# A change to a kernel

A Trainium2 kernel in raw Bass. Each change is traced through the code before it is run; then its result is given, and at the end why.

## The inputs

The reference program's inputs, by name, type and shape:

~~~text
x: float32 [8, 512, 512]
ctx_1024: float32 [8, 120, 512]
mask_Bx1xSxS2_ik1: int32 [8, 1, 512, 120]
L0_xattn_wq: float32 [512, 512]
L0_xattn_bq: float32 [512]
L0_xattn_wk: float32 [512, 512]
L0_xattn_bk: float32 [512]
L0_xattn_wv: float32 [512, 512]
L0_xattn_bv: float32 [512]
L0_xattn_wo: float32 [512, 512]
L0_xattn_bo: float32 [512]
L0_ffn_w1: float32 [2048, 512]
L0_ffn_b1: float32 [2048]
L0_ffn_w2: float32 [512, 2048]
L0_ffn_b2: float32 [512]
~~~

## The kernel

This version passes the check below.

~~~python
from contextlib import ExitStack
import concourse.bass as bass
from concourse import mybir
ALU = mybir.AluOpType
ACT = mybir.ActivationFunctionType
F32 = mybir.dt.float32
F32R = mybir.dt.float32r
BF16 = mybir.dt.bfloat16
I32 = mybir.dt.int32
AX_X = mybir.AxisListType.X
P = 128
LN_EPS = 1e-5
RMS_EPS = 1e-5
QUANT_FLOOR = 1e-5
QMAX = 127.0
MASKED_SCORE = 1e-9
MAGIC = 12582912.0
def xattn_bitffn_kernel(nc, x, ctx_in, mask, wq, bq, wk, bk, wv, bv, wo, bo, w1, b1, w2, b2, out):
    NB, S, D = x.shape
    S2 = ctx_in.shape[1]
    F = w1.shape[0]
    HD = 32
    HG = P // HD
    G = D // P
    T = S // P
    KD = D // P
    KF = F // P
    U = G * T
    CH = 512
    FC = F // CH
    GK = HG * S2
    SCALE = float(HD) ** -0.5
    assert S == CH and D == CH and GK <= CH and T == G and FC == 4 and KF == 16
    with ExitStack() as stack:
        def sb(name, shape, dt=F32):
            return stack.enter_context(nc.sbuf_tensor(name, shape, dt))
        def psum(name, shape, dt=F32):
            return stack.enter_context(nc.psum_tensor(name, shape, dt))
        def sem(name):
            return stack.enter_context(nc.semaphore(name))
        ident = sb("ident", [P, P])
        ident_b = sb("ident_b", [P, P], BF16)
        neg_half = sb("neg_half", [P, T])
        masked_c = sb("masked_c", [P, 1])
        bq_col = sb("bq_col", [P, G])
        bk_col = sb("bk_col", [P, G])
        bv_col = sb("bv_col", [P, G])
        bo_row = sb("bo_row", [P, D])
        b1_row = sb("b1_row", [P, F])
        b2_row = sb("b2_row", [P, D])
        wq_h = sb("wq_h", [P, KD, D], F32R)
        wq_l = sb("wq_l", [P, KD, D], F32R)
        wo_h = sb("wo_h", [P, KD, D], F32R)
        wo_l = sb("wo_l", [P, KD, D], F32R)
        wk_s = sb("wk_s", [P, KD, D])
        wv_s = sb("wv_s", [P, KD, D])
        w1T = sb("w1T", [P, KD, F], BF16)
        w2T = sb("w2T", [P, KF, D], BF16)
        w_abs = sb("w_abs", [P, 2, 4])
        w_mean = sb("w_mean", [P, 2])
        w_inv = sb("w_inv", [P, 2])
        w_deq = sb("w_deq", [P, 2])
        hid = sb("hid", [P, 2, F])
        probT = sb("probT", [P, 2, HG, S])
        x2 = sb("x2", [P, T, D])
        xn = sb("xn", [P, T, D])
        xnT_h = sb("xnT_h", [P, KD, S], F32R)
        xnT_l = sb("xnT_l", [P, KD, S], F32R)
        kblk = sb("kblk", [P, G, HG, S2])
        v_s = sb("v_s", [S2, D])
        hidden_key = sb("hidden_key", [P, T, S2], I32)
        qT = sb("qT", [P, G, S])
        ctx_s = qT[0:S2, G - 1]
        prob = sb("prob", [P, 4, GK])
        ctxT = prob[:, 2].rearrange("p (k c) -> p k c", k=KD)
        oT_h = sb("oT_h", [P, G, S], F32R)
        oT_l = sb("oT_l", [P, G, S], F32R)
        nmax = sb("nmax", [P, 4, HG])
        psums = sb("psums", [P, 4, HG])
        pinv = sb("pinv", [P, 4, HG])
        neg_one = sb("neg_one", [P, HG])
        bn1 = sb("bn1", [P, T, 6])
        mv1 = sb("mv1", [P, T, 2])
        veps1 = sb("veps1", [P, T])
        rstd1 = sb("rstd1", [P, T])
        bn2 = sb("bn2", [P, T, 6])
        mv2 = sb("mv2", [P, T, 2])
        ln2 = sb("ln2", [P, 6, T])
        y = sb("y", [P, T, D])
        yq = sb("yq", [P, 4, T])
        y_deq = sb("y_deq", [P, T])
        q_x = sb("q_x", [P, T, D], BF16)
        q_xT = sb("q_xT", [P, KD, P], BF16)
        hs = sb("hs", [P, 7, T])
        h_deq = sb("h_deq", [P, T])
        q_h = sb("q_h", [P, F], BF16)
        q_hT = sb("q_hT", [P, KF, P], BF16)
        ones = q_hT[:, 0:2].rearrange("p k q -> p (k q)").bitcast(F32)
        ps_s = [psum(f"ps_s{i}", [P, CH]) for i in range(3)]
        ps_t = [psum(f"ps_t{i}", [P, CH]) for i in range(2)]
        ps_a = psum("ps_a", [P, CH])
        ps_f = [psum(f"ps_f{i}", [P, CH]) for i in range(2)]
        names = """wq_in wk_in wv_in wo_in piece0_in piece1_in wq_high wq_split wo_high wo_split bias_in bias_col_in x_loaded res_loaded ctx_loaded mask_loaded out0 out1 out2 out3
            consts_pool consts_dve waits_over bias_ready
            w_abs_done w_sum_full w_clipped w_magic wT_full wT_evac w_stats kblk_zero xT_low oT_low
            ln1_part ln1_stats ln1_veps ln1_rstd xn_ready xres_ready hidden_ready
            kv_full ctx_evac k_evac v_evac pt_full pt_evac qo_full qo_evac
            sc_full sc_masked sc_max exp_done inv_ready prob_ready
            wo_full x2_ready ln2_part ln2_stats ln2_math
            y_ready y_abs y_scales y_magic qx_ready x2b2_ready
            f_full f_evac gelu_done sq_done h_abs h_rms h_scales h_magic qh_ready""".split()
        s = {n: sem(n) for n in names}
        per = dict(x_loaded=16, res_loaded=16, ctx_loaded=16, mask_loaded=16, out0=16, out1=16, out2=16, out3=16,
                   ln1_part=T, ln1_stats=T, ln1_veps=1, ln1_rstd=1, xn_ready=T, xres_ready=T, hidden_ready=1,
                   kv_full=3, ctx_evac=1, k_evac=1, v_evac=1, pt_full=KD + U, pt_evac=KD + U, qo_full=2 * G, qo_evac=2 * G, xT_low=KD, oT_low=G,
                   sc_full=U, sc_masked=U, sc_max=U, exp_done=U, inv_ready=U, prob_ready=U,
                   wo_full=T, x2_ready=T, ln2_part=T, ln2_stats=T, ln2_math=7,
                   y_ready=T, y_abs=T, y_scales=6, y_magic=T, qx_ready=T, x2b2_ready=T,
                   f_full=8 * T, f_evac=8 * T, gelu_done=T, sq_done=T, h_abs=T, h_rms=2 * T, h_scales=4 * T,
                   h_magic=T, qh_ready=T)
        credit = dict(f_evac=2, qh_ready=2)
        def wait(eng, name, batch, k):
            v = batch * per[name] + (k + credit.get(name, 0))
            if not isinstance(v, int) or v > 0:
                eng.wait_ge(s[name], v)
        def wait_apart(eng, name, batch, k):
            v = batch * per[name] + (k + credit.get(name, 0))
            if isinstance(v, int):
                eng.wait_ge(s[name], v)
            else:
                eng.wait_ge(s[name], v).then_inc(s["waits_over"], 1)
        LAG = 3
        QO = [("q", 0), ("q", 1), ("q", 2), ("o", 0), ("q", 3), ("o", 1), ("o", 2), ("o", 3)]
        FU = []
        for t in range(T + 1):
            if t < T:
                FU += [("xT", t, 0)] + [("z", t, c) for c in range(FC)]
            if t > 0:
                FU += [("hT", t - 1, 0), ("hT", t - 1, 1), ("y", t - 1, 0)]
        x_v = x.rearrange("b (t p) d -> b p t d", p=P)
        w1_v = w1.rearrange("(j c p) d -> j p c d", p=P, c=KF // 4)
        w2_v = w2.rearrange("(j p) f -> j p f", p=P)
        WP = 4
        mask_v = mask.rearrange("b o (t p) k -> (b o) p t k", p=P)
        out_v = out.rearrange("b (t p) d -> b t p d", p=P)
        block = stack.enter_context(nc.Block())
        @block.sync
        def _(sp):
            sp.dma_start(xn[:], x_v[0]).then_inc(s["x_loaded"], 16)
            sp.dma_start(ctx_s, ctx_in[0]).then_inc(s["ctx_loaded"], 16)
            sp.dma_start(y[:], wq.rearrange("(k p) n -> p k n", p=P)).then_inc(s["wq_in"], 16)
            for v, dst in ((bq, bq_col), (bk, bk_col), (bv, bv_col)):
                sp.dma_start(dst[:], v.rearrange("(g p) -> p g", p=P), allow_slow_non_contiguous=True
                             ).then_inc(s["bias_col_in"], 16)
            for name, w, dst in (("wk_in", wk, wk_s), ("wv_in", wv, wv_s)):
                sp.dma_start(dst[:], w.rearrange("(k p) n -> p k n", p=P)).then_inc(s[name], 16)
            sp.dma_start(hidden_key[:], mask_v[0]).then_inc(s["mask_loaded"], 16)
            def load_piece(n):
                if 2 <= n < 2 * WP + 2:
                    sp.wait_ge(s["w_abs_done"], n - 1)
                elif n >= 2:
                    sp.wait_ge(s["wT_full"], 4 * (n - 2 * WP - 1))
                m, j = divmod(n % (2 * WP), WP)
                if m == 0:
                    dst, src = hid[:, n % 2].rearrange("p (c d) -> p c d", d=D), w1_v[j]
                else:
                    dst, src = hid[:, n % 2], w2_v[j]
                sp.dma_start(dst, src).then_inc(s[f"piece{n % 2}_in"], 16)
            load_piece(0)
            load_piece(1)
            sp.wait_ge(s["wq_split"], 1)
            sp.dma_start(y[:], wo.rearrange("(k p) n -> p k n", p=P)).then_inc(s["wo_in"], 16)
            for v, dst in ((bo, bo_row), (b1, b1_row), (b2, b2_row)):
                sp.dma_start(dst[:], v.rearrange("(a d) -> a d", a=1).to_broadcast([P, v.shape[0]])
                             ).then_inc(s["bias_in"], 16)
            sp.dma_start(x2[:], x_v[0]).then_inc(s["res_loaded"], 16)
            def prefetch(a):
                wait(sp, "pt_full", a, KD)
                sp.dma_start(xn[:], x_v[bass.ds(a + 1, 1)].rearrange("a p t d -> (a p) t d")
                             ).then_inc(s["x_loaded"], 16)
            def prefetch_ctx_and_mask(a):
                wait(sp, "sc_full", a, U)
                sp.dma_start(ctx_s, ctx_in[bass.ds(a + 1, 1)].rearrange("a k d -> (a k) d")
                             ).then_inc(s["ctx_loaded"], 16)
                wait(sp, "sc_masked", a, U)
                sp.dma_start(hidden_key[:], mask_v[bass.ds(a + 1, 1)].rearrange("a p t k -> (a p) t k")
                             ).then_inc(s["mask_loaded"], 16)
            def prefetch_residual(a):
                wait(sp, "x2b2_ready", a, T)
                sp.dma_start(x2[:], x_v[bass.ds(a + 1, 1)].rearrange("a p t d -> (a p) t d")
                             ).then_inc(s["res_loaded"], 16)
            def store(b, tiles):
                for t in tiles:
                    wait(sp, "f_evac", b, FU.index(("y", t, 0)) + 1)
                    sp.dma_start(out_v[bass.ds(b, 1), t].rearrange("a p d -> (a p) d"), y[:, t]
                                 ).then_inc(s[f"out{t}"], 16)
            for n in range(2, 2 * WP):
                load_piece(n)
            prefetch(0)
            for n in range(2 * WP, 4 * WP):
                load_piece(n)
            prefetch_ctx_and_mask(0)
            with sp.Fori(0, NB - 2) as b:
                prefetch_residual(b)
                prefetch(b + 1)
                store(b, range(T - 1))
                prefetch_ctx_and_mask(b + 1)
                store(b, (T - 1,))
            prefetch_residual(NB - 2)
            store(NB - 2, range(T))
            store(NB - 1, range(T))
            for t in range(T):
                wait(sp, f"out{t}", NB - 1, 16)
        @block.tensor
        def _(pe):
            def sum_weights():
                pe.wait_ge(s["w_abs_done"], 2 * WP)
                nc.tensor.matmul(ps_f[0][:, 0:2 * WP], ones, w_abs[:].rearrange("p m j -> p (m j)"),
                                 start=True, stop=True).then_inc(s["w_sum_full"], 1)
            def transpose_piece(n):
                m, j = divmod(n, WP)
                pe.wait_ge(s["w_magic"], n + 1)
                for q in range(4):
                    i = 4 * n + q
                    if i >= 2:
                        pe.wait_ge(s["wT_evac"], i - 1)
                    else:
                        pe.wait_ge(s["w_stats"], 1)
                    for c in range(4):
                        col = c * D + q * P if m == 0 else (4 * q + c) * P
                        last = nc.tensor.transpose(ps_f[i % 2][:, c * P:(c + 1) * P], hid[:, n % 2, col:col + P],
                                                   ident[:])
                    last.then_inc(s["wT_full"], 1)
            def product3(bank, k, kinds, last_k):
                for i, (a, b) in enumerate(kinds):
                    last = nc.tensor.matmul(bank, a, b, start=(k == 0 and i == 0), stop=(last_k and i == 2))
                return last
            def f_bank(b, use):
                n = FU.index(use)
                wait(pe, "f_evac", b, n - 1)
                return ps_f[n % 2]
            def ffn_xT(b, t):
                wait(pe, "qx_ready", b, t + 1)
                bank = f_bank(b, ("xT", t, 0))[:].bitcast(BF16)
                for k in range(KD):
                    last = nc.tensor.transpose(bank[:, k * P:(k + 1) * P], q_x[:, t, k * P:(k + 1) * P], ident_b[:])
                last.then_inc(s["f_full"], 1)
            def ffn_up(b, t):
                wait(pe, "f_evac", b, FU.index(("xT", t, 0)) + 1)
                for c in range(FC):
                    bank = f_bank(b, ("z", t, c))
                    for k in range(KD):
                        last = nc.tensor.matmul(bank[:], q_xT[:, k], w1T[:, k, c * CH:(c + 1) * CH],
                                                start=(k == 0), stop=(k == KD - 1))
                    last.then_inc(s["f_full"], 1)
            def ffn_hT(b, t):
                wait(pe, "qh_ready", b, t + 1)
                for j in range(2):
                    bank = f_bank(b, ("hT", t, j))[:].bitcast(BF16)
                    for i in range(8):
                        f = 8 * j + i
                        last = nc.tensor.transpose(bank[:, i * P:(i + 1) * P], q_h[:, f * P:(f + 1) * P],
                                                   ident_b[:])
                    last.then_inc(s["f_full"], 1)
            def ffn_down(b, t):
                wait(pe, "f_evac", b, FU.index(("hT", t, 1)) + 1)
                bank = f_bank(b, ("y", t, 0))
                for f in range(KF):
                    last = nc.tensor.matmul(bank[:], q_hT[:, f], w2T[:, f], start=(f == 0), stop=(f == KF - 1))
                last.then_inc(s["f_full"], 1)
            def ffn_piece(b, u):
                t, piece = divmod(u, 4)
                if piece == 0:
                    ffn_xT(b, t)
                elif piece == 1:
                    ffn_up(b, t)
                elif t > 0 and piece == 2:
                    ffn_hT(b, t - 1)
                elif t > 0:
                    ffn_down(b, t - 1)
            def a_bank_free(a, n):
                wait(pe, "qo_evac", a, n)
                what, g = QO[n - 1]
                if what == "o":
                    wait(pe, "oT_low", a if n >= 1 else a - 1, g + 1)
            def project_q(a, g):
                n = QO.index(("q", g))
                a_bank_free(a, n)
                if g == 0:
                    wait(pe, "xT_low", a, KD)
                for k in range(KD):
                    wh, wl = wq_h[:, k, g * P:(g + 1) * P], wq_l[:, k, g * P:(g + 1) * P]
                    last = product3(ps_a[:], k, ((wh, xnT_h[:, k]), (wh, xnT_l[:, k]), (wl, xnT_h[:, k])),
                                    k == KD - 1)
                last.then_inc(s["qo_full"], 1)
            def transpose_xn(a, blocks):
                wait(pe, "xn_ready", a, T)
                for k in blocks:
                    wait(pe, "pt_evac", a, k - 1)
                    if k >= 2:
                        wait(pe, "xT_low", a, k - 1)
                    for t in range(T):
                        last = nc.tensor.transpose(ps_t[k % 2][:, t * P:(t + 1) * P], xn[:, t, k * P:(k + 1) * P],
                                                   ident[:])
                    last.then_inc(s["pt_full"], 1)
            def before_units(a, first):
                wait(pe, "ctx_loaded", a, 16)
                wait(pe, "x2_ready", a - 1, 2)
                for k in range(KD):
                    last = nc.tensor.transpose(ps_s[2][:, k * S2:(k + 1) * S2], ctx_s[:, k * P:(k + 1) * P],
                                               ident[0:S2, 0:S2])
                last.then_inc(s["kv_full"], 1)
                if first:
                    pe.wait_ge(s["wq_split"], 1)
                project_q(a, 0)
                wait(pe, "ctx_evac", a, 1)
                wait(pe, "x2_ready", a - 1, T)
                if first:
                    pe.wait_ge(s["wk_in"], 16)
                    pe.wait_ge(s["wv_in"], 16)
                for g in range(G):
                    for k in range(KD):
                        last = nc.tensor.matmul(ps_s[0][:, g * S2:(g + 1) * S2], wk_s[:, k, g * P:(g + 1) * P],
                                                ctxT[:, k], start=(k == 0), stop=(k == KD - 1))
                last.then_inc(s["kv_full"], 1)
                for k in range(KD):
                    last = nc.tensor.matmul(ps_s[1][0:S2, :], ctxT[:, k], wv_s[:, k], start=(k == 0),
                                            stop=(k == KD - 1))
                last.then_inc(s["kv_full"], 1)
            def scores(a, u):
                g, t = divmod(u, T)
                if u == 0:
                    wait(pe, "k_evac", a, 1)
                elif u == 1:
                    wait(pe, "v_evac", a, 1)
                elif u >= 3:
                    wait(pe, "exp_done", a, u - 2)
                if t == 0:
                    wait(pe, "qo_evac", a, QO.index(("q", g)) + 1)
                nc.tensor.matmul(ps_s[u % 3][:, 0:GK], qT[:, g, t * P:(t + 1) * P], kblk[:, g],
                                 start=True, stop=True).then_inc(s["sc_full"], 1)
            def transpose_probs(a, u):
                n = KD + u
                wait(pe, "prob_ready", a, u + 1)
                wait(pe, "pt_evac", a, n - 1)
                if u < 2:
                    wait(pe, "xT_low", a, KD)
                for i in range(HG):
                    last = nc.tensor.transpose(ps_t[n % 2][0:S2, i * P:(i + 1) * P],
                                               prob[:, u % 4, i * S2:(i + 1) * S2], ident[:])
                last.then_inc(s["pt_full"], 1)
            def attend(a, g):
                n = QO.index(("o", g))
                a_bank_free(a, n)
                wait(pe, "pt_evac", a, KD + T * (g + 1))
                for i in range(HG):
                    h = g * HG + i
                    last = nc.tensor.matmul(ps_a[i * HD:(i + 1) * HD, :], v_s[:, h * HD:(h + 1) * HD],
                                            probT[0:S2, g % 2, i], start=True, stop=True)
                last.then_inc(s["qo_full"], 1)
            def project_out(a, tiles, first):
                if tiles[0] == 0:
                    wait(pe, "oT_low", a, G)
                    if first:
                        pe.wait_ge(s["wo_split"], 1)
                for t in tiles:
                    if t < 3:
                        wait(pe, "exp_done", a, U - 2 + t)
                    else:
                        wait(pe, "x2_ready", a, t - 2)
                    for k in range(KD):
                        oh, ol = oT_h[:, k, t * P:(t + 1) * P], oT_l[:, k, t * P:(t + 1) * P]
                        last = product3(ps_s[(t + 1) % 3][:], k, ((oh, wo_h[:, k]), (oh, wo_l[:, k]), (ol, wo_h[:, k])),
                                        k == KD - 1)
                    last.then_inc(s["wo_full"], 1)
            def step(b, attention=True, ffn=True, first=False, more=True):
                a = b + 1
                if attention:
                    before_units(a, first)
                for u in range(U):
                    g, t = divmod(u, T)
                    if attention:
                        scores(a, u)
                    if ffn:
                        ffn_piece(b, u)
                    if first and u == U // 2:
                        sum_weights()
                    if first and u > U // 2:
                        transpose_piece(u - U // 2 - 1)
                    if attention:
                        if t == 0 and g + 1 < G:
                            project_q(a, g + 1)
                        if t == 3 and g > 0:
                            attend(a, g - 1)
                        if u >= LAG:
                            transpose_probs(a, u - LAG)
                if first:
                    transpose_piece(2 * WP - 1)
                if attention:
                    for u in range(U - LAG, U):
                        transpose_probs(a, u)
                    if more:
                        transpose_xn(a + 1, (0, 1))
                    attend(a, G - 1)
                    if more:
                        transpose_xn(a + 1, (2, 3))
                if ffn:
                    ffn_hT(b, T - 1)
                if attention:
                    project_out(a, (0,), first)
                if ffn:
                    ffn_down(b, T - 1)
                if attention:
                    project_out(a, (1, 2, 3), first)
            pe.wait_ge(s["consts_pool"], 2)
            pe.wait_ge(s["consts_dve"], 1)
            transpose_xn(0, range(KD))
            step(-1, ffn=False, first=True)
            with pe.Fori(0, NB - 2) as b:
                step(b)
            step(NB - 2, more=False)
            step(NB - 1, attention=False)
        @block.scalar
        def _(act):
            def evac_pt(a, n):
                wait(act, "pt_full", a, n + 1)
                if n < KD:
                    nc.scalar.copy(xnT_h[:, n], ps_t[n % 2][:]).then_inc(s["pt_evac"], 1)
                else:
                    g, t = divmod(n - KD, T)
                    nc.scalar.copy(probT[0:S2, g % 2, :, t * P:(t + 1) * P],
                                   ps_t[n % 2][0:S2, :].rearrange("p (h q) -> p h q", h=HG)
                                   ).then_inc(s["pt_evac"], 1)
            def evac_qo(a, what, g):
                n = QO.index((what, g))
                wait(act, "qo_full", a, n + 1)
                if what == "q":
                    nc.scalar.activation(qT[:, g], ps_a[:], ACT.Identity, bias=bq_col[:, g:g + 1],
                                         scale=SCALE).then_inc(s["qo_evac"], 1)
                else:
                    nc.scalar.activation(oT_h[:, g], ps_a[:], ACT.Identity, bias=bv_col[:, g:g + 1]
                                         ).then_inc(s["qo_evac"], 1)
            def evac_ctx(a):
                wait(act, "kv_full", a, 1)
                nc.scalar.copy(ctxT, ps_s[2][:, 0:KD * S2].rearrange("p (k c) -> p k c", k=KD)
                               ).then_inc(s["ctx_evac"], 1)
            def evac_v(a):
                wait(act, "kv_full", a, 3)
                nc.scalar.copy(v_s[:], ps_s[1][0:S2, :]).then_inc(s["v_evac"], 1)
            def exps(a, u):
                wait(act, "sc_max", a, u + 1)
                for i in range(HG):
                    last = nc.scalar.activation(prob[:, u % 4, i * S2:(i + 1) * S2],
                                                ps_s[u % 3][:, i * S2:(i + 1) * S2], ACT.Exp,
                                                bias=nmax[:, u % 4, i:i + 1], accum_out=psums[:, u % 4, i:i + 1])
                last.then_inc(s["exp_done"], 1)
            def gelu(b, t):
                wait(act, "f_evac", b, FU.index(("z", t, FC - 1)) + 1)
                nc.scalar.activation(hid[:, t % 2], hid[:, t % 2], ACT.Gelu).then_inc(s["gelu_done"], 1)
            def square_h(b, t):
                wait(act, "gelu_done", b, t + 1)
                if t > 0:
                    wait(act, "f_full", b, FU.index(("hT", t - 1, 1)) + 1)
                nc.scalar.activation(q_h[:], hid[:, t % 2], ACT.Square, accum_out=hs[:, 0, t:t + 1]
                                     ).then_inc(s["sq_done"], 1)
            def sum_abs(n):
                act.wait_ge(s[f"piece{n % 2}_in"], 16 * (n // 2 + 1))
                if n:
                    act.wait_ge(s["w_abs_done"], n)
                m, j = divmod(n, WP)
                nc.scalar.activation(q_h[:], hid[:, n % 2], ACT.Abs, accum_out=w_abs[:, m, j:j + 1]
                                     ).then_inc(s["w_abs_done"], 1)
            def evac_piece(n):
                m, j = divmod(n, WP)
                for q in range(4):
                    i = 4 * n + q
                    act.wait_ge(s["wT_full"], i + 1)
                    if m == 0:
                        dst, src = w1T[:, q, j * CH:(j + 1) * CH], ps_f[i % 2][:]
                    else:
                        dst = w2T[:, 4 * q:4 * q + 4, j * P:(j + 1) * P]
                        src = ps_f[i % 2][:].rearrange("p (c d) -> p c d", c=4)
                    nc.scalar.activation(dst, src, ACT.Copy, bias=-MAGIC).then_inc(s["wT_evac"], 1)
            def step(b, attention=True, ffn=True, more=True, first=False):
                a = b + 1
                if attention:
                    evac_ctx(a)
                    evac_qo(a, "q", 0)
                    evac_v(a)
                for u in range(U):
                    g, t = divmod(u, T)
                    if attention:
                        exps(a, u)
                    if ffn and t == 2:
                        gelu(b, g)
                    if first and u < U // 2:
                        sum_abs(u)
                    if first and u == U // 2:
                        act.wait_ge(s["wo_in"], 16)
                        nc.scalar.copy(wo_h[:], y[:]).then_inc(s["wo_high"], 1)
                    if first and u > U // 2:
                        evac_piece(u - U // 2 - 1)
                    if attention and t == 3 and g > 0:
                        evac_qo(a, "o", g - 1)
                    if ffn and t == 3:
                        square_h(b, g)
                    if attention:
                        if t == 0 and g + 1 < G:
                            evac_qo(a, "q", g + 1)
                        if u >= LAG:
                            evac_pt(a, KD + u - LAG)
                if first:
                    evac_piece(2 * WP - 1)
                if attention:
                    for u in range(U - LAG, U):
                        evac_pt(a, KD + u)
                    if more:
                        evac_pt(a + 1, 0)
                        evac_pt(a + 1, 1)
                    evac_qo(a, "o", G - 1)
                    if more:
                        evac_pt(a + 1, 2)
                        evac_pt(a + 1, 3)
            for k in range(KD):
                evac_pt(0, k)
            act.wait_ge(s["wq_in"], 16)
            nc.scalar.copy(wq_h[:], y[:]).then_inc(s["wq_high"], 1)
            act.wait_ge(s["bias_ready"], 1)
            step(-1, ffn=False, first=True)
            with act.Fori(0, NB - 2) as b:
                step(b)
            step(NB - 2, more=False)
            step(NB - 1, attention=False)
        @block.vector
        def _(dve):
            v = nc.vector
            def weight_scales():
                dve.wait_ge(s["w_sum_full"], 1)
                v.tensor_reduce(out=w_mean[:], in_=ps_f[0][:, 0:2 * WP].rearrange("p (m j) -> p m j", m=2), op=ALU.add,
                                axis=AX_X).then_inc(s["w_stats"], 1)
                dve.wait_ge(s["w_stats"], 1)
                v.tensor_scalar(w_mean[:], w_mean[:], 1.0 / (D * F), QUANT_FLOOR, ALU.mult, ALU.max
                                ).then_inc(s["w_stats"], 1)
                dve.wait_ge(s["w_stats"], 2)
                v.reciprocal(w_inv[:], w_mean[:]).then_inc(s["w_stats"], 1)
                v.tensor_scalar(w_deq[:], w_mean[:], 1.0 / QMAX, None, ALU.mult).then_inc(s["w_stats"], 1)
                dve.wait_ge(s["w_stats"], 4)
            def quantize_piece(n):
                m = n // WP
                dve.wait_ge(s[f"piece{n % 2}_in"], 16 * (WP + n // 2 + 1))
                v.tensor_scalar(hid[:, n % 2], hid[:, n % 2], w_inv[:, m:m + 1], 1.0, ALU.mult, ALU.min
                                ).then_inc(s["w_clipped"], 1)
                dve.wait_ge(s["w_clipped"], n + 1)
                v.tensor_scalar(hid[:, n % 2], hid[:, n % 2], -1.0, MAGIC, ALU.max, ALU.add).then_inc(s["w_magic"], 1)
            def xT_low(a, k):
                wait(dve, "pt_evac", a, k + 1)
                v.tensor_tensor(xnT_l[:, k], ps_t[k % 2][:], xnT_h[:, k].bitcast(F32), ALU.subtract
                                ).then_inc(s["xT_low"], 1)
            def oT_low(a, g):
                n = QO.index(("o", g))
                wait(dve, "qo_evac", a, n + 1)
                v.scalar_tensor_tensor(oT_l[:, g], ps_a[:], bv_col[:, g:g + 1], oT_h[:, g].bitcast(F32),
                                       ALU.add, ALU.subtract).then_inc(s["oT_low"], 1)
            def ln1_stats(a, t):
                if t == 0:
                    wait(dve, "x_loaded", a, 16)
                v.bn_stats(out=bn1[:, t], in_=xn[:, t]).then_inc(s["ln1_part"], 1)
                wait_apart(dve, "ln1_part", a, t + 1)
                v.bn_aggr(out=mv1[:, t], in_=bn1[:, t]).then_inc(s["ln1_stats"], 1)
            def ln1_apply(a, t):
                wait(dve, "ln1_rstd", a, 1)
                v.tensor_scalar(xn[:, t], xn[:, t], mv1[:, t, 0:1], rstd1[:, t:t + 1], ALU.subtract, ALU.mult
                                ).then_inc(s["xn_ready"], 1)
            def hide(a):
                wait(dve, "mask_loaded", a, 16)
                v.tensor_scalar(hidden_key[:], hidden_key[:], 0.0, None, ALU.is_equal).then_inc(s["hidden_ready"], 1)
            def evac_k(a):
                wait(dve, "kv_full", a, 2)
                for i in range(HG):
                    r = slice(i * HD, (i + 1) * HD)
                    last = v.tensor_tensor(kblk[r, :, i], ps_s[0][r, 0:G * S2].rearrange("p (g c) -> p g c", g=G),
                                           bk_col[r].unsqueeze(2).to_broadcast([HD, G, S2]), ALU.add)
                last.then_inc(s["k_evac"], 1)
            def softmax_max(a, u):
                g, t = divmod(u, T)
                sc = ps_s[u % 3][:, 0:GK].rearrange("p (h c) -> p h c", h=HG)
                if u == 0:
                    wait(dve, "hidden_ready", a, 1)
                wait_apart(dve, "sc_full", a, u + 1)
                v.copy_predicated(sc, hidden_key[:, t].unsqueeze(1).to_broadcast([P, HG, S2]),
                                  masked_c[:].unsqueeze(2).to_broadcast([P, HG, S2])).then_inc(s["sc_masked"], 1)
                wait(dve, "sc_masked", a, u + 1)
                v.tensor_reduce(out=nmax[:, u % 4], in_=sc, op=ALU.max, axis=AX_X, negate=True
                                ).then_inc(s["sc_max"], 1)
            def residual(a, t):
                wait(dve, "wo_full", a, t + 1)
                wait(dve, "xres_ready", a, t + 1)
                v.tensor_tensor(x2[:, t], ps_s[(t + 1) % 3][:], x2[:, t], ALU.add).then_inc(s["x2_ready"], 1)
                wait(dve, "x2_ready", a, t + 1)
                v.bn_stats(out=bn2[:, t], in_=x2[:, t]).then_inc(s["ln2_part"], 1)
                wait_apart(dve, "ln2_part", a, t + 1)
                v.bn_aggr(out=mv2[:, t], in_=bn2[:, t]).then_inc(s["ln2_stats"], 1)
                wait(dve, f"out{t}", a - 1, 16)
                wait_apart(dve, "ln2_stats", a, t + 1)
                v.tensor_scalar(y[:, t], x2[:, t], mv2[:, t, 0:1], None, ALU.subtract).then_inc(s["y_ready"], 1)
                wait(dve, "y_ready", a, t + 1)
                v.tensor_reduce(out=yq[:, 0, t:t + 1], in_=y[:, t], op=ALU.max, axis=AX_X,
                                apply_absolute_value=True).then_inc(s["y_abs"], 1)
            def x_scales(b):
                wait(dve, "y_abs", b, T)
                wait(dve, "ln2_math", b, 7)
                v.tensor_tensor(yq[:, 1], yq[:, 0], ln2[:, 5], ALU.mult).then_inc(s["y_scales"], 1)
                wait(dve, "y_scales", b, 1)
                v.tensor_scalar(yq[:, 1], yq[:, 1], QUANT_FLOOR, None, ALU.max).then_inc(s["y_scales"], 1)
                wait(dve, "y_scales", b, 2)
                v.reciprocal(yq[:, 2], yq[:, 1]).then_inc(s["y_scales"], 1)
                v.tensor_scalar(y_deq[:], yq[:, 1], w_deq[:, 0:1], None, ALU.mult).then_inc(s["y_scales"], 1)
                wait(dve, "y_scales", b, 4)
                v.tensor_tensor(yq[:, 3], yq[:, 2], ln2[:, 5], ALU.mult).then_inc(s["y_scales"], 1)
                wait(dve, "y_scales", b, 5)
                v.tensor_scalar(yq[:, 3], yq[:, 3], QMAX, None, ALU.mult).then_inc(s["y_scales"], 1)
            def quantize_x(b, tiles):
                wait(dve, "y_scales", b, 6)
                for t in tiles:
                    v.tensor_scalar(y[:, t], y[:, t], yq[:, 3, t:t + 1], MAGIC, ALU.mult, ALU.add
                                    ).then_inc(s["y_magic"], 1)
            def f_bank(b, use):
                n = FU.index(use)
                wait(dve, "f_full", b, n + 1)
                return ps_f[n % 2]
            def evac_xT(b, t):
                bank = f_bank(b, ("xT", t, 0))[:].bitcast(BF16)
                v.tensor_copy(q_xT[:], bank[:, 0:KD * P].rearrange("p (k q) -> p k q", k=KD)
                              ).then_inc(s["f_evac"], 1)
            def evac_up(b, t):
                wait(dve, "qh_ready", b, t - 1)
                for c in range(FC):
                    bank = f_bank(b, ("z", t, c))
                    v.scalar_tensor_tensor(hid[:, t % 2, c * CH:(c + 1) * CH], bank[:], y_deq[:, t:t + 1],
                                           b1_row[:, c * CH:(c + 1) * CH], ALU.mult, ALU.add
                                           ).then_inc(s["f_evac"], 1)
            def abs_h(b, t):
                wait(dve, "gelu_done", b, t + 1)
                v.tensor_reduce(out=hs[:, 3, t:t + 1], in_=hid[:, t % 2], op=ALU.max, axis=AX_X,
                                apply_absolute_value=True).then_inc(s["h_abs"], 1)
            def quantize_h(b, t):
                wait(dve, "h_abs", b, t + 1)
                wait(dve, "h_rms", b, 2 * t + 2)
                v.tensor_scalar(hs[:, 4, t:t + 1], hs[:, 3, t:t + 1], hs[:, 2, t:t + 1], QUANT_FLOOR, ALU.mult, ALU.max
                                ).then_inc(s["h_scales"], 1)
                wait(dve, "h_scales", b, 4 * t + 1)
                v.reciprocal(hs[:, 5, t:t + 1], hs[:, 4, t:t + 1]).then_inc(s["h_scales"], 1)
                v.tensor_scalar(h_deq[:, t:t + 1], hs[:, 4, t:t + 1], w_deq[:, 1:2], None, ALU.mult
                                ).then_inc(s["h_scales"], 1)
                wait(dve, "h_scales", b, 4 * t + 3)
                v.tensor_scalar(hs[:, 6, t:t + 1], hs[:, 5, t:t + 1], hs[:, 2, t:t + 1], QMAX, ALU.mult, ALU.mult
                                ).then_inc(s["h_scales"], 1)
                wait(dve, "h_scales", b, 4 * t + 4)
                wait(dve, "sq_done", b, t + 1)
                v.tensor_scalar(hid[:, t % 2], hid[:, t % 2], hs[:, 6, t:t + 1], MAGIC, ALU.mult, ALU.add
                                ).then_inc(s["h_magic"], 1)
            def evac_hT(b, t):
                for j in range(2):
                    bank = f_bank(b, ("hT", t, j))[:].bitcast(BF16)
                    v.tensor_copy(q_hT[:, 8 * j:8 * j + 8], bank.rearrange("p (k q) -> p k q", k=8)
                                  ).then_inc(s["f_evac"], 1)
            def evac_down(b, t):
                bank = f_bank(b, ("y", t, 0))
                wait(dve, "x2b2_ready", b, t + 1)
                v.scalar_tensor_tensor(y[:, t], bank[:], h_deq[:, t:t + 1], y[:, t], ALU.mult, ALU.add
                                       ).then_inc(s["f_evac"], 1)
            def ffn_piece(b, u):
                t, piece = divmod(u, 4)
                if piece == 0:
                    evac_xT(b, t)
                    if t > 0:
                        quantize_h(b, t - 1)
                elif piece == 1:
                    evac_up(b, t)
                elif piece == 2 and t > 0:
                    evac_hT(b, t - 1)
                elif piece == 3:
                    abs_h(b, t)
                    if t > 0:
                        evac_down(b, t - 1)
            def step(b, attention=True, ffn=True, next_ln=True, first=False):
                a = b + 1
                if attention:
                    hide(a)
                if ffn:
                    x_scales(b)
                if attention:
                    evac_k(a)
                if ffn:
                    quantize_x(b, (0,))
                for u in range(U):
                    if attention:
                        softmax_max(a, u)
                    if ffn and u == 0:
                        quantize_x(b, range(1, T))
                    if ffn:
                        ffn_piece(b, u)
                    if attention and u % T == 3 and u > T:
                        oT_low(a, u // T - 1)
                    if attention and next_ln and 8 <= u < 12:
                        ln1_stats(a + 1, u - 8)
                    if attention and next_ln and 12 <= u < 16:
                        ln1_apply(a + 1, u - 12)
                    if first and u == U // 2:
                        dve.wait_ge(s["wo_high"], 1)
                        v.tensor_tensor(wo_l[:], y[:], wo_h[:].bitcast(F32), ALU.subtract).then_inc(s["wo_split"], 1)
                        weight_scales()
                    if first and u >= U // 2:
                        quantize_piece(u - U // 2)
                if ffn:
                    quantize_h(b, T - 1)
                if attention:
                    if next_ln:
                        xT_low(a + 1, 0)
                        xT_low(a + 1, 1)
                    oT_low(a, G - 1)
                    if next_ln:
                        xT_low(a + 1, 2)
                        xT_low(a + 1, 3)
                if ffn:
                    evac_hT(b, T - 1)
                if attention:
                    residual(a, 0)
                if ffn:
                    evac_down(b, T - 1)
                if attention:
                    for t in range(1, T):
                        residual(a, t)
            v.memset(ones, 1.0).then_inc(s["consts_dve"], 1)
            v.memset(masked_c[:], MASKED_SCORE).then_inc(s["f_evac"], credit["f_evac"])
            v.memset(kblk[:], 0.0).then_inc(s["kblk_zero"], 1)
            for t in range(T):
                ln1_stats(0, t)
            for t in range(T):
                ln1_apply(0, t)
            for k in range(KD):
                xT_low(0, k)
            dve.wait_ge(s["bias_col_in"], 48)
            v.tensor_scalar(bq_col[:], bq_col[:], SCALE, None, ALU.mult).then_inc(s["bias_ready"], 1)
            dve.wait_ge(s["wq_high"], 1)
            v.tensor_tensor(wq_l[:], y[:], wq_h[:].bitcast(F32), ALU.subtract).then_inc(s["wq_split"], 1)
            dve.wait_ge(s["kblk_zero"], 1)
            step(-1, ffn=False, first=True)
            dve.wait_ge(s["bias_in"], 48)
            with dve.Fori(0, NB - 2) as b:
                step(b)
            step(NB - 2, next_ln=False)
            step(NB - 1, attention=False)
        @block.gpsimd
        def _(pool):
            gp = nc.gpsimd
            def ln1_math(a):
                wait_apart(pool, "ln1_stats", a, T)
                gp.tensor_scalar(veps1[:], mv1[:, :, 1], LN_EPS, 1.0, ALU.add, ALU.mult).then_inc(s["ln1_veps"], 1)
                wait(pool, "ln1_veps", a, 1)
                gp.tensor_tensor(rstd1[:], veps1[:], neg_half[:], ALU.pow).then_inc(s["ln1_rstd"], 1)
            def add_bo(a, t):
                wait(pool, "res_loaded", a, 16)
                gp.tensor_tensor(x2[:, t], x2[:, t], bo_row[:], ALU.add).then_inc(s["xres_ready"], 1)
            def ln2_math(b):
                wait_apart(pool, "ln2_stats", b, T)
                gp.tensor_scalar(ln2[:, 0], mv2[:, :, 1], LN_EPS, 1.0, ALU.add, ALU.mult).then_inc(s["ln2_math"], 1)
                wait(pool, "ln2_math", b, 1)
                gp.tensor_tensor(ln2[:, 1], ln2[:, 0], neg_half[:], ALU.pow).then_inc(s["ln2_math"], 1)
                wait(pool, "ln2_math", b, 2)
                gp.tensor_tensor(ln2[:, 2], mv2[:, :, 1], ln2[:, 1], ALU.mult).then_inc(s["ln2_math"], 1)
                wait(pool, "ln2_math", b, 3)
                gp.tensor_tensor(ln2[:, 3], ln2[:, 2], ln2[:, 1], ALU.mult).then_inc(s["ln2_math"], 1)
                wait_apart(pool, "ln2_math", b, 4)
                gp.tensor_scalar(ln2[:, 3], ln2[:, 3], RMS_EPS, 1.0, ALU.add, ALU.mult).then_inc(s["ln2_math"], 1)
                wait(pool, "ln2_math", b, 5)
                gp.tensor_tensor(ln2[:, 4], ln2[:, 3], neg_half[:], ALU.pow).then_inc(s["ln2_math"], 1)
                wait(pool, "ln2_math", b, 6)
                gp.tensor_tensor(ln2[:, 5], ln2[:, 4], ln2[:, 1], ALU.mult).then_inc(s["ln2_math"], 1)
            def round_x(b, t):
                wait_apart(pool, "y_magic", b, t + 1)
                gp.tensor_scalar(q_x[:, t], y[:, t], 1.0, -MAGIC, ALU.mult, ALU.add).then_inc(s["qx_ready"], 1)
            def add_b2(b, t):
                wait(pool, "qx_ready", b, t + 1)
                gp.tensor_tensor(y[:, t], x2[:, t], b2_row[:], ALU.add).then_inc(s["x2b2_ready"], 1)
            def normalize(a, u):
                wait(pool, "exp_done", a, u + 1)
                gp.tensor_tensor(pinv[:, u % 4], psums[:, u % 4], neg_one[:], ALU.pow).then_inc(s["inv_ready"], 1)
                wait(pool, "inv_ready", a, u + 1)
                pr = prob[:, u % 4].rearrange("p (h c) -> p h c", h=HG)
                gp.tensor_tensor(pr, pr, pinv[:, u % 4].unsqueeze(2).to_broadcast([P, HG, S2]), ALU.mult
                                 ).then_inc(s["prob_ready"], 1)
            def rms_h(b, t):
                wait_apart(pool, "sq_done", b, t + 1)
                gp.tensor_scalar(hs[:, 1, t:t + 1], hs[:, 0, t:t + 1], 1.0 / F, RMS_EPS, ALU.mult, ALU.add
                                 ).then_inc(s["h_rms"], 1)
                wait(pool, "h_rms", b, 2 * t + 1)
                gp.tensor_tensor(hs[:, 2, t:t + 1], hs[:, 1, t:t + 1], neg_half[:, 0:1], ALU.pow
                                 ).then_inc(s["h_rms"], 1)
            def round_h(b, t):
                wait_apart(pool, "h_magic", b, t + 1)
                gp.tensor_scalar(q_h[:], hid[:, t % 2], 1.0, -MAGIC, ALU.mult, ALU.add
                                 ).then_inc(s["qh_ready"], 1)
            def step(b, attention=True, ffn=True, next_ln=True):
                a = b + 1
                if ffn:
                    ln2_math(b)
                    for t in range(T):
                        round_x(b, t)
                for u in range(U):
                    g, t = divmod(u, T)
                    if attention and next_ln and u == 11:
                        ln1_math(a + 1)
                    if attention:
                        normalize(a, u)
                    if ffn and t == 3:
                        rms_h(b, g)
                    if ffn and t == 0 and g > 0:
                        round_h(b, g - 1)
                    if ffn and u < T:
                        add_b2(b, u)
                    if attention and 12 <= u:
                        add_bo(a, u - 12)
                if ffn:
                    round_h(b, T - 1)
            gp.memset(ident[:], 0.0).then_inc(s["consts_pool"], 1)
            pool.wait_ge(s["consts_pool"], 1)
            gp.affine_select(out=ident[:], in_=ident[:], compare_op=ALU.not_equal, fill=1.0, base=0,
                             pattern=[[-1, P]], channel_multiplier=1).then_inc(s["consts_pool"], 1)
            pool.wait_ge(s["consts_pool"], 2)
            gp.tensor_copy(ident_b[:], ident[:]).then_inc(s["consts_pool"], 1)
            gp.memset(neg_half[:], -0.5).then_inc(s["consts_pool"], 1)
            gp.memset(neg_one[:], -1.0).then_inc(s["consts_pool"], 1)
            gp.memset(hs[:, 6], 0.0).then_inc(s["qh_ready"], credit["qh_ready"])
            pool.wait_ge(s["consts_pool"], 5)
            ln1_math(0)
            pool.wait_ge(s["bias_in"], 48)
            step(-1, ffn=False)
            with pool.Fori(0, NB - 2) as b:
                step(b)
            step(NB - 2, next_ln=False)
            step(NB - 1, attention=False)
_INS = ['x', 'ctx_1024', 'mask_Bx1xSxS2_ik1', 'L0_xattn_wq', 'L0_xattn_bq', 'L0_xattn_wk', 'L0_xattn_bk',
        'L0_xattn_wv', 'L0_xattn_bv', 'L0_xattn_wo', 'L0_xattn_bo', 'L0_ffn_w1', 'L0_ffn_b1', 'L0_ffn_w2', 'L0_ffn_b2']
_OUTS = [((8, 512, 512), 'float32')]
def kernel(**inputs):
    import numpy as _np
    import concourse.bacc as _bacc
    from concourse import mybir as _mybir
    from concourse.bass_utils import run_bass_kernel_spmd as _run
    nc = _bacc.Bacc("TRN2", target_bir_lowering=False, num_devices=1, dynamic_dma_scratch_size=1024)
    arrays, args = {}, []
    for name in _INS:
        a = _np.ascontiguousarray(inputs[name])
        arrays[f"in_{name}_dram"] = a
        args.append(nc.dram_tensor(f"in_{name}_dram", a.shape, _mybir.dt.from_np(a.dtype), kind="ExternalInput").ap())
    for i, (shape, dtype) in enumerate(_OUTS):
        dt = _mybir.dt.from_np(_np.dtype(dtype))
        args.append(nc.dram_tensor(f"out_{i}_dram", shape, dt, kind="ExternalOutput").ap())
    xattn_bitffn_kernel(nc, *args)
    r = _run(nc, [arrays], core_ids=[0])
    return r.results[0]["out_0_dram"]
~~~

## The check

Each version is built for the chip and then run in the instruction-level simulator with its race detector on. The run must end, and the outputs must be finite and agree with the reference within bounds. A version can fail by a data race, a semaphore race, a deadlock, NaN or inf, wrong values, a read of memory that it has not written, or a refusal by the build. The simulator fills memory that was never written with NaN and refuses most reads of bytes that still belong to an earlier tile.

## Change 1, to the kernel above

~~~diff
--- before.py
+++ after.py
@@ -130,6 +130,8 @@
             else:
                 eng.wait_ge(s[name], v).then_inc(s["waits_over"], 1)
         LAG = 3
+        LN1_STATS = (2, 4, 6, 8)
+        LN1_APPLY = (10, 12, 14, 13)
         QO = [("q", 0), ("q", 1), ("q", 2), ("o", 0), ("q", 3), ("o", 1), ("o", 2), ("o", 3)]
         FU = []
         for t in range(T + 1):
@@ -194,10 +196,8 @@
                     wait(sp, "f_evac", b, FU.index(("y", t, 0)) + 1)
                     sp.dma_start(out_v[bass.ds(b, 1), t].rearrange("a p d -> (a p) d"), y[:, t]
                                  ).then_inc(s[f"out{t}"], 16)
-            for n in range(2, 2 * WP):
-                load_piece(n)
             prefetch(0)
-            for n in range(2 * WP, 4 * WP):
+            for n in range(2, 4 * WP):
                 load_piece(n)
             prefetch_ctx_and_mask(0)
             with sp.Fori(0, NB - 2) as b:
@@ -702,10 +702,10 @@
                         ffn_piece(b, u)
                     if attention and u % T == 3 and u > T:
                         oT_low(a, u // T - 1)
-                    if attention and next_ln and 8 <= u < 12:
-                        ln1_stats(a + 1, u - 8)
-                    if attention and next_ln and 12 <= u < 16:
-                        ln1_apply(a + 1, u - 12)
+                    if attention and next_ln and u in LN1_STATS:
+                        ln1_stats(a + 1, LN1_STATS.index(u))
+                    if attention and next_ln and u in LN1_APPLY:
+                        ln1_apply(a + 1, LN1_APPLY.index(u))
                     if first and u == U // 2:
                         dve.wait_ge(s["wo_high"], 1)
                         v.tensor_tensor(wo_l[:], y[:], wo_h[:].bitcast(F32), ALU.subtract).then_inc(s["wo_split"], 1)
@@ -809,12 +809,12 @@
                         round_x(b, t)
                 for u in range(U):
                     g, t = divmod(u, T)
-                    if attention and next_ln and u == 11:
-                        ln1_math(a + 1)
+                    if ffn and t == 0 and g > 0:
+                        rms_h(b, g - 1)
                     if attention:
                         normalize(a, u)
-                    if ffn and t == 3:
-                        rms_h(b, g)
+                    if attention and next_ln and u == LN1_STATS[-1] + 1:
+                        ln1_math(a + 1)
                     if ffn and t == 0 and g > 0:
                         round_h(b, g - 1)
                     if ffn and u < T:
@@ -822,6 +822,7 @@
                     if attention and 12 <= u:
                         add_bo(a, u - 12)
                 if ffn:
+                    rms_h(b, T - 1)
                     round_h(b, T - 1)
             gp.memset(ident[:], 0.0).then_inc(s["consts_pool"], 1)
             pool.wait_ge(s["consts_pool"], 1)
~~~

### Trace

1. The diff, in order.
 - Two new tuples: `LN1_STATS = (2, 4, 6, 8)` and `LN1_APPLY = (10, 12, 14, 13)`.
 - SP: `prefetch(0)` moves ahead of pieces 2 to 7; the two piece loops merge. Touches `xn`, `x_loaded`, `hid`, `piece*_in`.
 - DVE: the four `ln1_stats(a + 1, ·)` calls move from u = 8..11 to u = 2, 4, 6, 8; `ln1_apply` moves from u = 12..15 to u = 10, 12, 13, 14. Touches `xn`, `bn1`, `mv1`, `ln1_*`, `xn_ready`.
 - Pool: `rms_h(b, g)` moves from t == 3 to the start of the next group, ahead of `normalize`; the last goes after the u loop. `ln1_math(a + 1)` moves from u = 11, before `normalize`, to u = 9, after it. Touches `hs`, `h_rms`, `veps1`, `rstd1`.

2. The tuples. `LN1_APPLY.index(u)` gives u = 10 → tile 0, 12 → tile 1, 14 → tile 2, 13 → tile 3. So tile 3 is normalized before tile 2. Does any reader count on tile order? The reader is `transpose_xn`, with `wait(pe, "xn_ready", a, T)`, which wants all four increments. All four tiles are covered once each, and the permutation does not matter.

3. SP preamble. `prefetch(0)` waits `pt_full` ≥ 0·20 + 4. Could that stall the pieces? Those four transposes are PE's first work, `transpose_xn(0, range(KD))`. SP has just passed `sp.wait_ge(s["wq_split"], 1)`. DVE posts that after the four `xT_low(0, k)`, each behind `pt_evac`, itself behind `pt_full`. So the count is already 4 and the load issues at once, bringing `x_loaded` to 32. Overwriting `xn` is safe because the four transposes that read it have completed by that count, and the statistics and apply of batch 0 precede them through `xn_ready`.

4. Pieces 2 to 15 keep their waits. `load_piece(2)` waits `w_abs_done` ≥ 1, `load_piece(9)` waits ≥ 8, and `load_piece(10)` waits `wT_full` ≥ 4. ACT's `sum_abs(u)` for u < 8 comes after `exps(0, u)`. None of these waits moves ahead of something that it needs.

5. The first DVE step, b = -1, a = 0. At u = 2, `ln1_stats(1, 0)` does `wait(dve, "x_loaded", a, 16)` with batch 1: 16 + 16 = 32. Step 3 supplies it with no help from the u loop. The old piece order would have needed `sum_abs(5)` before that, so the SP move serves this step. At u = 8, the fourth statistics call brings `ln1_stats` to 8. Pool at u = 9 waits for 8, then posts `ln1_rstd` = 2. DVE at u = 10 waits `ln1_rstd` ≥ 2. Pool's `normalize(0, 9)` before it needs `exp_done` 10, hence `sc_max` 10, which DVE posts at u = 9. No cycle here.

6. The loop, first trip: b = 0, a = 1. DVE at u = 2 calls `ln1_stats(2, 0)`, so the wait is `x_loaded` ≥ 2·16 + 16 = 48. Who posts the third 16? The loads of `xn` are the initial one (16), `prefetch(0)` (32), and then `prefetch(b + 1)` in SP's loop. That last call stands behind `prefetch_residual(b)` on the same queue, whose first line is `wait(sp, "x2b2_ready", a, T)`, with a = 0: `x2b2_ready` ≥ 4. So does the fourth `x2b2_ready` depend on DVE having passed u = 2?

7. Follow it through Pool's step(0). `add_b2(b, u)` runs under `if ffn and u < T`, once for each u = 0..3, after `normalize(a, u)` in the same trip. `add_b2(0, 3)` therefore stands behind `normalize(1, 3)`, whose first line is `wait(pool, "exp_done", a, u + 1)`: 16 + 4 = 20. ACT posts `exp_done` 20 at the end of `exps(1, 3)`, which waits `sc_max` ≥ 16 + 4 = 20. DVE posts `sc_max` 20 only in `softmax_max(1, 3)`, at u = 3. That call stands behind the blocked `ln1_stats(2, 0)` of u = 2 in DVE's own stream.

8. So the chain closes. DVE u = 2 needs `x_loaded` 48; SP needs `x2b2_ready` 4; Pool needs `exp_done` 20; ACT needs `sc_max` 20; DVE must reach u = 3. Can any link be met from elsewhere? `x2b2_ready` is incremented only in `add_b2`, and at this point only `add_b2(0, 0)` to `(0, 2)` can run, giving 3. `sc_max`, without credit, is posted only in `softmax_max`; in step(-1) it reached 16, and u = 0..2 bring it to 19. `credit` holds only `f_evac` and `qh_ready`. Each engine's waits sit in its own program, and the Trainium skill's architecture page gives every engine its own instruction stream, synchronized only through semaphores, so nothing lets DVE go past its wait.

9. Was this chain harmless before? With statistics at u = 8, DVE had already posted `sc_max` for u = 3, so `add_b2(0, 3)` could run and SP could load batch 2 first. The move to u = 2 is what closes the cycle; statistics starting at u = 4 would come after `softmax_max(1, 3)`. The SP hunk reorders only the preamble and leaves `prefetch_residual(b)` before `prefetch(b + 1)`.

10. The Pool `rms_h` move. `rms_h(b, g - 1)` at u = 4g waits `sq_done` for tile g - 1, posted by ACT at u = 4g - 1. DVE's `quantize_h(b, g - 1)` at u = 4g needs `h_rms`, and Pool posts it before `normalize(a, 4g)`. `round_h` follows. No new cycle is visible, and `hs` columns are per tile.

11. Is there an earlier fault in step(-1)? `mv1` is rewritten by DVE at u = 2 after Pool's `ln1_math(0)`; DVE passed `ln1_rstd` ≥ 1 in `ln1_apply(0, 0)`, so that read is over. `rstd1` is rewritten at Pool u = 9, behind `exp_done` 10 and so behind `sc_max` 10, which follows the batch 0 applies that `xn_ready` and `xT_low` already closed out. Nothing fails sooner.

12. Forecast. The prologue and step(-1) run through; then in the first loop trip DVE, SP, Pool and ACT wait on each other, with PE soon stalling behind them. It is independent of timing, since every link is program order or a unique increment. The fault is a hang.

Verdict before the run: it deadlocks (chance of passing: 2 in 100).

### Result

The version deadlocked.

~~~text
DeadlockException: Deadlock detected!
simulate(): machine quiescent with 17 timeline(s) still parked — deadlock:
  Core 0: PL waits for ACT, ACT waits for DVE, DVE waits for SP, SP waits for PL.
  The program has branches, so an instruction said to be still to come may never run.
  Core 0: PL is stuck at I-4352 (TensorTensor, kernel.py:788): exp_done (Sem152) is 19 and must be >= 20. ACT I-2576 (Activation, kernel.py:453) adds 1 on each pass of its loop, and ACT is stuck in th
~~~

## Trying a fix

Steps 6 to 8 found this cycle. PL stuck at `exp_done` 19 of 20 is `normalize(1, 3)`, waiting for ACT's `exps(1, 3)`; DVE waits for SP. The message is cut after ACT. A repair can free batch 2's `x_loaded` from `x2b2_ready`; swapping SP's two loads keeps the early statistics.

~~~diff
--- before.py
+++ after.py
@@ -202,6 +202,6 @@
             prefetch_ctx_and_mask(0)
             with sp.Fori(0, NB - 2) as b:
+                prefetch(b + 1)
                 prefetch_residual(b)
-                prefetch(b + 1)
                 store(b, range(T - 1))
                 prefetch_ctx_and_mask(b + 1)
~~~

`prefetch(b + 1)` now waits only for `pt_full` 20(b + 1) + 4, which the previous step's `transpose_xn` supplies, so `x_loaded` 48 arrives without Pool. The guard on overwriting `xn` is unchanged. The residual load follows, still behind `x2b2_ready`, and `add_bo` needs it only at u = 12. The remaining risk is a race or later cycle that the hang hid, in the early `bn1`, `mv1` and `rstd1` rewrites or the moved `rms_h`; the traced waits order all of these. Chance of passing: 90 in 100.

The patched version passed the check.

The run confirms that the cycle is gone and that no hidden fault fails this check; no chip ran it. The swap cures the fault, and gives up no part of the change. "`x_loaded` 48 arrives without Pool" holds only for the same trip: `pt_full` 24 rests on Pool's `ln1_math(1)` before it. The hunks were not tested singly.

## Why change 1 failed

The deciding rule comes from the code: each engine runs its own program in order, and a load that DVE needs may not stand on SP's queue behind a wait that needs later DVE work.

What protected SP's old order was the place of the statistics: at u = 8, DVE had long posted `sc_max` for u = 3.

A chip would hang too (not run): the Trainium skill's page on debugging hangs names an unsatisfiable set of semaphore waits as a cause of hangs.

The trace in hindsight. The forecast of a hang was right, and steps 6 to 8 decided it; their counts recount. Step 9 holds too: its remark that the SP hunk left `prefetch_residual(b)` ahead of `prefetch(b + 1)` points at the order that the repair swaps. The patched version keeps the `rms_h` move and the permuted `LN1_APPLY`, and its pass agrees with steps 2 and 10, though it tests neither alone. No step rested on left-out lines.

To carry over. When a consumer's wait is moved earlier in an engine's loop, find the DMA that meets it, list every wait ahead of that DMA on its issuing queue, and follow each back to see whether it needs work the consumer's engine has yet to reach; do this for a loop trip as well as the preamble.
